# A change to a kernel

A Trainium2 kernel in Tile. Each change is traced through the code before it is run; then its result is given, and at the end why.

## The kernel

This version passes the check below.

~~~python
from collections import deque
from contextlib import ExitStack
import concourse.bass as bass
import concourse.tile as tile
from concourse import mybir
from concourse._compat import with_exitstack
from concourse.masks import make_identity
F32 = mybir.dt.float32
BF16 = mybir.dt.bfloat16
I32 = mybir.dt.int32
AF = mybir.ActivationFunctionType
ALU = mybir.AluOpType
AX = mybir.AxisListType
PSUM = bass.MemoryType.PSUM
P = 128
HEADS = 16
HD = 16
PAD = 32
HPG = 4
NG = HEADS // HPG
ICW = 512
EPS = 1e-5
NEG = -1e30
QBLK = 32
MBITS = 3
def merge(*lists):
    items = []
    for n, units in enumerate(lists):
        for i, u in enumerate(units):
            items.append(((i + 0.5) / len(units), n, u))
    items.sort(key=lambda t: t[:2])
    return [u for _, _, u in items]
@with_exitstack
def kernel_body(
    ctx: ExitStack,
    tc: tile.TileContext,
    x: bass.AP,
    mem: bass.AP,
    wq: bass.AP,
    wkv: bass.AP,
    wout: bass.AP,
    bout: bass.AP,
    w_fc: bass.AP,
    b_fc: bass.AP,
    w_proj: bass.AP,
    b_proj: bass.AP,
    out: bass.AP,
):
    nc = tc.nc
    B, N, D = x.shape
    M = mem.shape[1]
    HID = w_fc.shape[0]
    NT = N // P
    TT = B * NT
    KC = D // P
    HC = HID // P
    scale = HD ** -0.5
    xf = x.flatten_outer_dims()
    of = out.flatten_outer_dims()
    const = ctx.enter_context(tc.tile_pool(name="const", bufs=1))
    small = ctx.enter_context(tc.tile_pool(name="small", bufs=4))
    x_all = const.tile([P, TT, D], F32, name="x_all")
    for b in range(B):
        for half in range(2):
            t0 = b * NT + half * NT // 2
            nc.sync.dma_start(
                out=x_all[:, t0 : t0 + NT // 2, :],
                in_=xf[t0 * P : (t0 + NT // 2) * P, :].rearrange("(t p) d -> p t d", p=P),
            )
    ctx_sb = const.tile([M, B, D], F32, name="ctx_sb")
    nc.scalar.dma_start(out=ctx_sb, in_=mem.rearrange("b m d -> m b d"))
    ident = const.tile([P, P], F32, name="ident")
    make_identity(nc, ident)
    identb = const.tile([P, P], BF16, name="identb")
    nc.vector.tensor_copy(identb, ident)
    mask_q = const.tile([P, P], BF16, name="mask_q")
    nc.gpsimd.memset(mask_q, 0.0)
    nc.gpsimd.affine_select(
        out=mask_q, in_=mask_q, compare_op=ALU.is_ge, fill=NEG, base=0,
        pattern=[[-1, P]], channel_multiplier=1,
    )
    mask_k = const.tile([P, P], BF16, name="mask_k")
    nc.gpsimd.memset(mask_k, 0.0)
    nc.gpsimd.affine_select(
        out=mask_k, in_=mask_k, compare_op=ALU.is_ge, fill=NEG, base=0,
        pattern=[[1, P]], channel_multiplier=-1,
    )
    ident4 = ident.rearrange("p (c r) -> p c r", r=PAD)
    onerow = const.tile([P, 1], F32, name="onerow")
    nc.vector.tensor_reduce(onerow, ident4[:, :, HD], axis=AX.X, op=ALU.add)
    pick = const.tile([P, NG, HEADS], F32, name="pick")
    nc.gpsimd.memset(pick, 0.0)
    for g in range(NG):
        nc.vector.tensor_copy(pick[:, g, g * HPG : (g + 1) * HPG], ident4[:, :, HD])
    spread = const.tile([HEADS, HEADS, PAD], F32, name="spread")
    nc.vector.tensor_copy(
        spread, ident[0:HEADS, 0:HEADS].unsqueeze(2).broadcast_to([HEADS, HEADS, PAD])
    )
    ones3 = const.tile([3, P], BF16, name="ones3")
    nc.gpsimd.memset(ones3, 1.0)
    wqp = const.tile([P, KC, HEADS, PAD], F32, name="wqp")
    wkp = const.tile([P, KC, HEADS, PAD], F32, name="wkp")
    wv = const.tile([P, KC, D], F32, name="wv")
    wop = const.tile([P, NG, D], F32, name="wop")
    nc.gpsimd.memset(wqp, 0.0)
    nc.gpsimd.memset(wkp, 0.0)
    nc.gpsimd.memset(wop, 0.0)
    for c in range(HPG):
        nc.scalar.dma_start(
            out=wop[c * PAD : c * PAD + HD, :, :],
            in_=wout.rearrange("(g c d) n -> c d g n", c=HPG, d=HD)[c],
        )
    nc.scalar.dma_start(out=wv, in_=wkv[:, D : 2 * D].rearrange("(k p) n -> p k n", p=P))
    NBIAS = 2 * D + HID
    bias3 = const.tile([3, NBIAS], BF16, name="bias3")
    with tc.tile_pool(name="load", bufs=1) as load:
        wq_sb = load.tile([P, KC, D], F32, name="wq_sb")
        nc.scalar.dma_start(out=wq_sb, in_=wq.rearrange("(k p) n -> p k n", p=P))
        wk_sb = load.tile([P, KC, D], F32, name="wk_sb")
        nc.scalar.dma_start(out=wk_sb, in_=wkv[:, 0:D].rearrange("(k p) n -> p k n", p=P))
        for k in range(KC):
            nc.gpsimd.tensor_copy(
                wqp[:, k, :, 0:HD], wq_sb[:, k, :].rearrange("p (h d) -> p h d", d=HD)
            )
            nc.gpsimd.tensor_copy(
                wkp[:, k, :, 0:HD], wk_sb[:, k, :].rearrange("p (h d) -> p h d", d=HD)
            )
        braw = load.tile([3, NBIAS], F32, name="braw")
        nc.scalar.dma_start(out=braw[:, 0:D], in_=bout.partition_broadcast(3))
        nc.scalar.dma_start(out=braw[:, D : 2 * D], in_=b_proj.partition_broadcast(3))
        nc.scalar.dma_start(out=braw[:, 2 * D :], in_=b_fc.partition_broadcast(3))
        bacc_ = load.tile([3, NBIAS], F32, name="bacc_")
        for r in range(3):
            part = load.tile([3, NBIAS], BF16, name=f"part{r}")
            nc.vector.tensor_copy(part, braw)
            if r == 0:
                nc.vector.tensor_scalar(bacc_, part, ident[0:3, 0:1], None, ALU.mult)
            else:
                nc.vector.scalar_tensor_tensor(
                    bacc_ if r < 2 else bias3, part, ident[0:3, r : r + 1], bacc_, ALU.mult, ALU.add
                )
            if r < 2:
                nc.vector.tensor_sub(braw, braw, part)
    B_OUT, B_PROJ, B_FC = 0, D, 2 * D
    wfcT = const.tile([P, KC, HID], BF16, name="wfcT")
    wprT = const.tile([P, HC, D], BF16, name="wprT")
    def stats(t, mv):
        st = small.tile([P, 6], F32, name="st")
        nc.vector.bn_stats(st, x_all[:, t, :])
        nc.vector.bn_aggr(mv[:, t, :], st)
    def inv_std(mv, rstd, t0, t1):
        n = t1 - t0
        v = small.tile([P, n], F32, name="v")
        nc.vector.tensor_scalar(v, mv[:, t0:t1, 1], EPS, None, ALU.add)
        s = small.tile([P, n], F32, name="s")
        nc.scalar.activation(s, v, AF.Sqrt)
        y = small.tile([P, n], F32, name="y")
        nc.vector.reciprocal(y, s)
        e = small.tile([P, n], F32, name="e")
        nc.vector.tensor_mul(e, y, y)
        nc.vector.tensor_mul(e, e, v)
        nc.vector.tensor_scalar(e, e, -0.5, 1.5, ALU.mult, ALU.add)
        nc.vector.tensor_mul(rstd[:, t0:t1], y, e)
    def block_quant(pool, src, n, dst):
        nb = n // QBLK
        src3 = src.rearrange("p (n k) -> p n k", k=QBLK)
        amax = small.tile([P, nb], F32, name=f"amax{n}")
        nc.vector.tensor_reduce(amax, src3, axis=AX.X, op=ALU.max, apply_absolute_value=True)
        mag = small.tile([P, nb], F32, name=f"mag{n}")
        nc.vector.tensor_scalar(
            mag.bitcast(I32), amax.bitcast(I32), 0x7F800000, 0x00400000,
            ALU.bitwise_and, ALU.bitwise_or,
        )
        nc.vector.tensor_scalar(
            mag, mag, 1.5 * 2.0 ** -126, 2.0 ** (23 - MBITS), ALU.max, ALU.mult
        )
        magb = mag.unsqueeze(2).broadcast_to([P, nb, QBLK])
        up = pool.tile([P, n], F32, name=f"up{n}")
        up3 = up.rearrange("p (n k) -> p n k", k=QBLK)
        nc.vector.tensor_tensor(up3, src3, magb, ALU.add)
        nc.gpsimd.tensor_tensor(
            dst.rearrange("p (n k) -> p n k", k=QBLK), up3, magb, ALU.subtract
        )
    mv1 = const.tile([P, TT, 2], F32, name="mv1")
    rstd1 = const.tile([P, TT], F32, name="rstd1")
    for b in range(B):
        for t in range(b * NT, (b + 1) * NT):
            stats(t, mv1)
        inv_std(mv1, rstd1, b * NT, (b + 1) * NT)
    mv2 = const.tile([P, TT, 2], F32, name="mv2")
    rstd2 = const.tile([P, TT], F32, name="rstd2")
    with ExitStack() as actx:
        ap = lambda name, bufs, **kw: actx.enter_context(tc.tile_pool(name=name, bufs=bufs, **kw))
        keep = ap("keep", 1)
        xtp = ap("xtp", 2)
        qkp = ap("qkp", 2)
        osp = ap("osp", 2)
        work = ap("work", 3)
        wst = ap("wst", 2)
        ps_st = ap("ps_st", 2, space=PSUM)
        ps_av = ap("ps_av", 1, space=PSUM)
        ps_s = ap("ps_s", 3, space=PSUM)
        NJ = NT + 1
        vaugs = [keep.tile([P, NJ, HEADS, PAD], F32, name=f"vaug{i}") for i in range(2)]
        mpads = [keep.tile([P, NT, HPG, PAD], F32, name=f"mpad{i}") for i in range(2)]
        for i in range(2):
            nc.gpsimd.memset(mpads[i], 0.0)
            nc.gpsimd.memset(vaugs[i], 0.0)
            nc.gpsimd.memset(vaugs[i][:, :, :, HD : HD + 1], 1.0)
        def s_tile(shape, dtype=F32):
            return ps_s.tile(shape, dtype, tag="s", name="s_ps")
        xT, cT, qT, kT, o_sb = {}, {}, {}, {}, {}
        def norm_unit(b, it):
            def emit():
                if it == 0:
                    xT[b] = xtp.tile([P, KC, N], F32, name="xT")
                t = b * NT + it
                xh = work.tile([P, D], F32, name="xh")
                nc.vector.tensor_scalar(
                    xh, x_all[:, t, :], mv1[:, t, 0:1], rstd1[:, t : t + 1],
                    ALU.subtract, ALU.mult,
                )
                tp = s_tile([P, KC, P])
                for k in range(KC):
                    nc.tensor.transpose(tp[:, k, :], xh[:, k * P : (k + 1) * P], ident)
                nc.scalar.copy(xT[b][:, :, it * P : (it + 1) * P], tp)
            return emit
        def mem_unit(b):
            def emit():
                cT[b] = xtp.tile([P, KC, M], F32, name="cT")
                tp = s_tile([P, KC, M])
                for k in range(KC):
                    nc.tensor.transpose(
                        tp[:, k, :], ctx_sb[:, b, k * P : (k + 1) * P], ident[0:M, 0:M]
                    )
                nc.scalar.copy(cT[b], tp)
            return emit
        def v_unit(b, jt):
            def emit():
                src, nj = (cT[b], M) if jt == NT else (xT[b][:, :, jt * P : (jt + 1) * P], P)
                vp = s_tile([P, D])
                for k in range(KC):
                    nc.tensor.matmul(
                        vp[:nj, :], src[:, k, :], wv[:, k, :], start=(k == 0), stop=(k == KC - 1)
                    )
                nc.scalar.copy(
                    vaugs[b % 2][:nj, jt, :, 0:HD],
                    vp[:nj, :].rearrange("p (h d) -> p h d", d=HD),
                )
            return emit
        def qk_unit(b, g, which, part):
            def emit():
                key = (b, g)
                if part == 0:
                    if which == "q":
                        qT[key] = qkp.tile([P, N], F32, name="qT")
                    else:
                        kT[key] = qkp.tile([P, N + M], F32, name="kT")
                w = wqp if which == "q" else wkp
                lo, n, src = (N, M, cT[b]) if part == 2 else (
                    part * ICW, ICW, xT[b][:, :, part * ICW : (part + 1) * ICW])
                pp = s_tile([P, ICW])
                for k in range(KC):
                    nc.tensor.matmul(
                        pp[:, :n],
                        w[:, k, g * HPG : (g + 1) * HPG, :].rearrange("p h d -> p (h d)"),
                        src[:, k, :],
                        start=(k == 0),
                        stop=(k == KC - 1),
                    )
                if which == "q":
                    nc.scalar.copy(qT[key][:, lo : lo + n], pp[:, :n])
                else:
                    nc.scalar.activation(
                        kT[key][:, lo : lo + n], pp[:, :n], AF.Identity, bias=onerow
                    )
            return emit
        def chunks(it):
            end = (it + 1) * P
            spans = [[lo, min(lo + ICW, end)] for lo in range(0, end, ICW)]
            if spans[-1][1] - spans[-1][0] + M <= ICW:
                mem_at = len(spans) - 1
            else:
                lo, hi = spans[-1]
                spans[-1:] = [[lo, hi - P], [hi - P, hi]]
                mem_at = len(spans) - 1
            return [(lo, hi, i == mem_at) for i, (lo, hi) in enumerate(spans)]
        mxs = {}
        def max_unit(b, g, it, ci, c):
            spans = chunks(it)
            lo, hi, with_mem = spans[ci]
            many = len(spans) > 1
            def emit():
                q, k = qT[b, g], kT[b, g]
                mpad = mpads[(b * NG + g) % 2]
                if many and ci == 0 and c == 0:
                    mxs[b, g, it] = small.tile([P, HPG, len(spans)], F32, name=f"mx{len(spans)}")
                rows = slice(c * PAD, (c + 1) * PAD)
                lhsT = q[rows, it * P : (it + 1) * P]
                w = hi - lo
                sp = s_tile([P, ICW])
                diag = hi == (it + 1) * P
                nc.tensor.matmul(
                    sp[:, 0:w], lhsT, k[rows, lo:hi], start=True, stop=not (diag or with_mem)
                )
                if with_mem:
                    nc.tensor.matmul(
                        sp[:, w : w + M], lhsT, k[rows, N : N + M], start=False, stop=not diag
                    )
                if diag:
                    nc.tensor.matmul(sp[:, w - P : w], identb, mask_q, start=False, stop=True)
                tot = w + (M if with_mem else 0)
                if many:
                    nc.vector.tensor_reduce(
                        mxs[b, g, it][:, c, ci : ci + 1], sp[:, 0:tot], axis=AX.X, op=ALU.max
                    )
                    if ci == len(spans) - 1 and c == HPG - 1:
                        nc.vector.tensor_reduce(
                            mpad[:, it, :, HD], mxs.pop((b, g, it)), axis=AX.X, op=ALU.max,
                            negate=True,
                        )
                else:
                    nc.vector.tensor_reduce(
                        mpad[:, it, c, HD : HD + 1], sp[:, 0:tot], axis=AX.X, op=ALU.max,
                        negate=True,
                    )
            return emit
        def put_max_unit(b, g, half):
            def emit():
                mpad = mpads[(b * NG + g) % 2]
                tp = s_tile([P, ICW])
                for i in range(ICW // P):
                    nc.tensor.transpose(
                        tp[:, i * P : (i + 1) * P],
                        mpad[:, half * (ICW // P) + i, :, :].rearrange("p c r -> p (c r)"),
                        ident,
                    )
                cols = qT[b, g][:, half * ICW : (half + 1) * ICW]
                nc.vector.tensor_add(cols, cols, tp)
            return emit
        def pre_units(kk):
            b, g = divmod(kk, NG)
            units = []
            if g == 0:
                units.append(mem_unit(b))
                units += [norm_unit(b, it) for it in range(NT)]
                units += [v_unit(b, jt) for jt in range(NJ)]
            units += [qk_unit(b, g, "k", p) for p in range(3)]
            units += [qk_unit(b, g, "q", p) for p in range(2)]
            half = None
            for it in range(NT):
                for ci in range(len(chunks(it))):
                    units += [max_unit(b, g, it, ci, c) for c in range(HPG)]
                if half is not None:
                    units.append(half)
                    half = None
                if it % (ICW // P) == ICW // P - 1:
                    half = put_max_unit(b, g, it // (ICW // P))
            units.append(half)
            return units
        late = deque()
        av = {}
        def score_unit(b, g, ic, n, js, pair):
            jt = js[n]
            def emit():
                q, k = qT[b, g], kT[b, g]
                if (b, g, ic, pair) == (b, 0, 0, 0) and n == 0:
                    o_sb[b] = osp.tile([P, NG, N], F32, name="o_sb")
                nj = M if jt == NT else P
                j0 = N if jt == NT else jt * P
                i0 = ic * ICW if jt == NT else max(jt * P, ic * ICW)
                off = i0 - ic * ICW
                w = ICW - off
                diag = jt != NT and jt * P >= ic * ICW
                st = ps_st.tile([P, 2, ICW], F32, name="st_ps")
                for e in range(2):
                    c = pair * 2 + e
                    rows = slice(c * PAD, (c + 1) * PAD)
                    nc.tensor.matmul(
                        st[:nj, e, :w], k[rows, j0 : j0 + nj], q[rows, i0 : i0 + w],
                        start=True, stop=not diag,
                    )
                if diag:
                    for e in range(2):
                        nc.tensor.matmul(st[:, e, 0:P], identb, mask_k, start=False, stop=True)
                pt = work.tile([P, 2, ICW], F32, name="pt")
                nc.scalar.activation(pt[:nj, :, :w], st[:nj, :, :w], AF.Exp, scale=scale)
                def times_v():
                    if n == 0 and pair == 0:
                        av[b, g, ic] = ps_av.tile([P, ICW], F32, name="av_ps")
                    acc = av[b, g, ic]
                    for e in range(2):
                        c = pair * 2 + e
                        nc.tensor.matmul(
                            acc[c * PAD : (c + 1) * PAD, off:],
                            vaugs[b % 2][:nj, jt, g * HPG + c, :],
                            pt[:nj, e, :w],
                            start=(n == 0),
                            stop=(n == len(js) - 1),
                        )
                    if n == len(js) - 1 and pair == 1:
                        nc.scalar.copy(
                            o_sb[b][:, g, ic * ICW : (ic + 1) * ICW], av.pop((b, g, ic))
                        )
                late.append(times_v)
                while len(late) > 2:
                    late.popleft()()
            return emit
        def main_units(kk):
            b, g = divmod(kk, NG)
            units = []
            for ic in range(N // ICW):
                js = list(range((ic + 1) * ICW // P)) + [NT]
                for n in range(len(js)):
                    units += [score_unit(b, g, ic, n, js, pair) for pair in range(2)]
            return units
        recips = {}
        def sums_unit(b, ic):
            def emit():
                cols = slice(ic * ICW, (ic + 1) * ICW)
                sp = s_tile([P, ICW])
                for g in range(NG):
                    nc.tensor.matmul(
                        sp[:HEADS, :], pick[:, g, :], o_sb[b][:, g, cols],
                        start=(g == 0), stop=(g == NG - 1),
                    )
                recips[b, ic] = work.tile([HEADS, ICW], F32, name="rs")
                nc.vector.reciprocal(recips[b, ic], sp[:HEADS, :])
            return emit
        def divide_unit(b, ic, g):
            def emit():
                cols = slice(ic * ICW, (ic + 1) * ICW)
                rp = s_tile([P, ICW])
                nc.tensor.matmul(
                    rp,
                    spread[:, g * HPG : (g + 1) * HPG, :].rearrange("p h r -> p (h r)"),
                    recips[b, ic],
                    start=True,
                    stop=True,
                )
                nc.vector.tensor_mul(o_sb[b][:, g, cols], o_sb[b][:, g, cols], rp)
            return emit
        def wout_unit(b, it):
            def emit():
                t = b * NT + it
                yp = s_tile([P, D])
                for g in range(NG):
                    nc.tensor.matmul(
                        yp, o_sb[b][:, g, it * P : (it + 1) * P], wop[:, g, :],
                        start=(g == 0), stop=False,
                    )
                nc.tensor.matmul(yp, ones3, bias3[:, B_OUT : B_OUT + D], start=False, stop=True)
                nc.vector.tensor_add(x_all[:, t, :], x_all[:, t, :], yp)
                stats(t, mv2)
            return emit
        def end_units(b):
            units = []
            for ic in range(N // ICW):
                units.append(sums_unit(b, ic))
            for ic in range(N // ICW):
                units += [divide_unit(b, ic, g) for g in range(NG)]
                units += [wout_unit(b, ic * ICW // P + i) for i in range(ICW // P)]
            return units
        def wfc_unit(r):
            def emit():
                w = wst.tile([P, D], F32, name="wf")
                nc.sync.dma_start(out=w, in_=w_fc[r * P : (r + 1) * P, :])
                wb = wst.tile([P, D], BF16, name="wfb")
                block_quant(wst, w, D, wb)
                tp = s_tile([P, KC, P], BF16)
                for k in range(KC):
                    nc.tensor.transpose(tp[:, k, :], wb[:, k * P : (k + 1) * P], identb)
                nc.vector.tensor_copy(wfcT[:, :, r * P : (r + 1) * P], tp)
            return emit
        def wpr_unit(r, q):
            def emit():
                w = wst.tile([P, D], F32, name="wf")
                nc.sync.dma_start(
                    out=w, in_=w_proj[r * P : (r + 1) * P, q * D : (q + 1) * D]
                )
                wb = wst.tile([P, D], BF16, name="wfb")
                block_quant(wst, w, D, wb)
                tp = s_tile([P, KC, P], BF16)
                for k in range(KC):
                    nc.tensor.transpose(tp[:, k, :], wb[:, k * P : (k + 1) * P], identb)
                nc.vector.tensor_copy(
                    wprT[:, q * KC : (q + 1) * KC, r * P : (r + 1) * P], tp
                )
            return emit
        w_units = [wfc_unit(r) for r in range(HID // P)]
        w_units += [wpr_unit(r, q) for r in range(D // P) for q in range(HID // D)]
        last = B * NG - 1
        for u in pre_units(0):
            u()
        for kk in range(last + 1):
            b, g = divmod(kk, NG)
            extra = []
            if g == 0 and b > 0:
                extra = end_units(b - 1)
            elif b == 0 and g > 0:
                n = -(-len(w_units) // (NG - 1))
                extra = w_units[(g - 1) * n : g * n]
            for u in merge(main_units(kk), pre_units(kk + 1) if kk < last else [], extra):
                u()
        while late:
            late.popleft()()
        for u in end_units(B - 1):
            u()
    inv_std(mv2, rstd2, 0, TT)
    ffn = ctx.enter_context(tc.tile_pool(name="ffn", bufs=3))
    ps_h = ctx.enter_context(tc.tile_pool(name="ps_h", bufs=2, space=PSUM))
    ps_t = ctx.enter_context(tc.tile_pool(name="ps_t", bufs=1, space=PSUM))
    ps_y = ctx.enter_context(tc.tile_pool(name="ps_y", bufs=2, space=PSUM))
    xqT, hq = {}, {}
    def in_unit(t):
        xh = ffn.tile([P, D], F32, name="xh2")
        nc.vector.tensor_scalar(
            xh, x_all[:, t, :], mv2[:, t, 0:1], rstd2[:, t : t + 1], ALU.subtract, ALU.mult
        )
        xq = ffn.tile([P, D], BF16, name="xq")
        block_quant(ffn, xh, D, xq)
        tp = ps_t.tile([P, KC, P], BF16, name="xt_ps")
        for k in range(KC):
            nc.tensor.transpose(tp[:, k, :], xq[:, k * P : (k + 1) * P], identb)
        xqT[t] = ffn.tile([P, KC, P], BF16, name="xqT")
        nc.scalar.copy(xqT[t], tp)
    def hid_unit(t):
        hp = ps_h.tile([P, HID], F32, name="h_ps")
        src = xqT.pop(t)
        for n in range(HID // ICW):
            cols = slice(n * ICW, (n + 1) * ICW)
            for k in range(KC):
                nc.tensor.matmul(
                    hp[:, cols], src[:, k, :], wfcT[:, k, cols], start=(k == 0), stop=False
                )
            nc.tensor.matmul(
                hp[:, cols], ones3, bias3[:, B_FC + n * ICW : B_FC + (n + 1) * ICW],
                start=False, stop=True,
            )
        h = ffn.tile([P, HID], F32, name="h")
        nc.scalar.activation(h, hp, AF.Gelu)
        hq[t] = ffn.tile([P, HID], BF16, name="hq")
        block_quant(ffn, h, HID, hq[t])
    def out_unit(t):
        src = hq.pop(t)
        tp = ps_t.tile([P, HC, P], BF16, name="ht_ps")
        for k in range(HC):
            nc.tensor.transpose(tp[:, k, :], src[:, k * P : (k + 1) * P], identb)
        hT = ffn.tile([P, HC, P], BF16, name="hT")
        nc.scalar.copy(hT, tp)
        yp = ps_y.tile([P, D], F32, name="y_ps")
        for k in range(HC):
            nc.tensor.matmul(yp, hT[:, k, :], wprT[:, k, :], start=(k == 0), stop=False)
        nc.tensor.matmul(yp, ones3, bias3[:, B_PROJ : B_PROJ + D], start=False, stop=True)
        y = ffn.tile([P, D], F32, name="y_sb")
        nc.vector.tensor_add(y, x_all[:, t, :], yp)
        nc.sync.dma_start(out=of[t * P : (t + 1) * P, :], in_=y)
    for t in range(TT + 2):
        if t < TT:
            in_unit(t)
        if 1 <= t <= TT:
            hid_unit(t - 1)
        if t >= 2:
            out_unit(t - 2)
_INS = [
    "x", "ctx_1024", "L0_xattn_Wq", "L0_xattn_Wkv", "L0_xattn_Wout", "L0_xattn_bout",
    "L0_ffn_w_fc", "L0_ffn_b_fc", "L0_ffn_w_proj", "L0_ffn_b_proj",
]
_OUTS = [((4, 1024, 256), "float32")]
def kernel(**inputs):
    import numpy as _np
    import concourse.bacc as _bacc
    import concourse.tile as _tile
    from concourse import mybir as _mybir
    from concourse.bass_utils import run_bass_kernel_spmd as _run
    nc = _bacc.Bacc("TRN2", target_bir_lowering=False, num_devices=1)
    arrays, args = {}, []
    for name in _INS:
        a = _np.ascontiguousarray(inputs[name])
        arrays[f"in_{name}_dram"] = a
        args.append(nc.dram_tensor(f"in_{name}_dram", a.shape, _mybir.dt.from_np(a.dtype), kind="ExternalInput").ap())
    for i, (shape, dtype) in enumerate(_OUTS):
        dt = _mybir.dt.from_np(_np.dtype(dtype))
        args.append(nc.dram_tensor(f"out_{i}_dram", shape, dt, kind="ExternalOutput").ap())
    with _tile.TileContext(nc) as tc:
        kernel_body(tc, *args)
    r = _run(nc, [arrays], core_ids=[0])
    got = tuple(r.results[0][f"out_{i}_dram"] for i in range(len(_OUTS)))
    return got[0]
~~~

## The check

Each version is built for the chip and then run in the instruction-level simulator with its race detector on. The run must end, and the outputs must be finite and agree with the reference within bounds. A version can fail by a data race, a semaphore race, a deadlock, NaN or inf, wrong values, a read of memory that it has not written, or a refusal by the build. The simulator fills memory that was never written with NaN and refuses most reads of bytes that still belong to an earlier tile. Tile gives a tile its slot at its first write; tiles of one tag take their slots in the order in which the code first writes them, while other ready work may be reordered; a deadlock over slots is found when the kernel is built.

## Change 1, to the kernel above

~~~diff
--- before.py
+++ after.py
@@ -73,21 +73,16 @@
     make_identity(nc, ident)
     identb = const.tile([P, P], BF16, name="identb")
     nc.vector.tensor_copy(identb, ident)
-    mask_q = const.tile([P, P], BF16, name="mask_q")
-    nc.gpsimd.memset(mask_q, 0.0)
+    ZW = ICW - P
+    tri = const.tile([P, ICW], F32, name="tri")
+    nc.gpsimd.memset(tri, 0.0)
     nc.gpsimd.affine_select(
-        out=mask_q, in_=mask_q, compare_op=ALU.is_ge, fill=NEG, base=0,
+        out=tri[:, ZW:], in_=tri[:, ZW:], compare_op=ALU.is_ge, fill=NEG, base=0,
         pattern=[[-1, P]], channel_multiplier=1,
     )
-    mask_k = const.tile([P, P], BF16, name="mask_k")
-    nc.gpsimd.memset(mask_k, 0.0)
-    nc.gpsimd.affine_select(
-        out=mask_k, in_=mask_k, compare_op=ALU.is_ge, fill=NEG, base=0,
-        pattern=[[1, P]], channel_multiplier=-1,
-    )
     ident4 = ident.rearrange("p (c r) -> p c r", r=PAD)
-    onerow = const.tile([P, 1], F32, name="onerow")
-    nc.vector.tensor_reduce(onerow, ident4[:, :, HD], axis=AX.X, op=ALU.add)
+    negrow = const.tile([P, 1], F32, name="negrow")
+    nc.vector.tensor_reduce(negrow, ident4[:, :, HD], axis=AX.X, op=ALU.add, negate=True)
     pick = const.tile([P, NG, HEADS], F32, name="pick")
     nc.gpsimd.memset(pick, 0.0)
     for g in range(NG):
@@ -193,27 +188,32 @@
         ap = lambda name, bufs, **kw: actx.enter_context(tc.tile_pool(name=name, bufs=bufs, **kw))
         keep = ap("keep", 1)
         xtp = ap("xtp", 2)
-        qkp = ap("qkp", 2)
-        osp = ap("osp", 2)
-        work = ap("work", 3)
+        qkp = ap("qkp", 3)
+        osp = ap("osp", 3)
+        work = ap("work", 2)
+        ptp = ap("ptp", 7)
         wst = ap("wst", 2)
         ps_st = ap("ps_st", 2, space=PSUM)
         ps_av = ap("ps_av", 1, space=PSUM)
         ps_s = ap("ps_s", 3, space=PSUM)
-        NJ = NT + 1
-        vaugs = [keep.tile([P, NJ, HEADS, PAD], F32, name=f"vaug{i}") for i in range(2)]
+        actx.enter_context(tc.manual_schedule())
+        KEYS = M + N
+        NJ = -(-KEYS // P)
+        NIC = N // ICW
+        VW = HD + 1
+        vaugs = [
+            keep.tile([P, NJ, HEADS * VW + PAD - VW], F32, name=f"vaug{i}") for i in range(2)
+        ]
         mpads = [keep.tile([P, NT, HPG, PAD], F32, name=f"mpad{i}") for i in range(2)]
         for i in range(2):
             nc.gpsimd.memset(mpads[i], 0.0)
-            nc.gpsimd.memset(vaugs[i], 0.0)
-            nc.gpsimd.memset(vaugs[i][:, :, :, HD : HD + 1], 1.0)
+            nc.gpsimd.memset(vaugs[i], 1.0)
+        junk = keep.tile([P, ICW], BF16, name="junk")
         def s_tile(shape, dtype=F32):
             return ps_s.tile(shape, dtype, tag="s", name="s_ps")
-        xT, cT, qT, kT, o_sb = {}, {}, {}, {}, {}
+        xT, qT, kT, o_sb = {}, {}, {}, {}
         def norm_unit(b, it):
             def emit():
-                if it == 0:
-                    xT[b] = xtp.tile([P, KC, N], F32, name="xT")
                 t = b * NT + it
                 xh = work.tile([P, D], F32, name="xh")
                 nc.vector.tensor_scalar(
@@ -223,28 +223,31 @@
                 tp = s_tile([P, KC, P])
                 for k in range(KC):
                     nc.tensor.transpose(tp[:, k, :], xh[:, k * P : (k + 1) * P], ident)
-                nc.scalar.copy(xT[b][:, :, it * P : (it + 1) * P], tp)
+                nc.scalar.copy(xT[b][:, :, M + it * P : M + (it + 1) * P], tp)
             return emit
         def mem_unit(b):
             def emit():
-                cT[b] = xtp.tile([P, KC, M], F32, name="cT")
+                xT[b] = xtp.tile([P, KC, KEYS], F32, name="xT")
                 tp = s_tile([P, KC, M])
                 for k in range(KC):
                     nc.tensor.transpose(
                         tp[:, k, :], ctx_sb[:, b, k * P : (k + 1) * P], ident[0:M, 0:M]
                     )
-                nc.scalar.copy(cT[b], tp)
+                nc.scalar.copy(xT[b][:, :, 0:M], tp)
             return emit
         def v_unit(b, jt):
             def emit():
-                src, nj = (cT[b], M) if jt == NT else (xT[b][:, :, jt * P : (jt + 1) * P], P)
+                nj = min(P, KEYS - jt * P)
                 vp = s_tile([P, D])
                 for k in range(KC):
                     nc.tensor.matmul(
-                        vp[:nj, :], src[:, k, :], wv[:, k, :], start=(k == 0), stop=(k == KC - 1)
+                        vp[:nj, :], xT[b][:, k, jt * P : jt * P + nj], wv[:, k, :],
+                        start=(k == 0), stop=(k == KC - 1),
                     )
                 nc.scalar.copy(
-                    vaugs[b % 2][:nj, jt, :, 0:HD],
+                    vaugs[b % 2][:nj, jt, 0 : HEADS * VW].rearrange(
+                        "p (h d) -> p h d", d=VW
+                    )[:, :, 0:HD],
                     vp[:nj, :].rearrange("p (h d) -> p h d", d=HD),
                 )
             return emit
@@ -255,16 +258,16 @@
                     if which == "q":
                         qT[key] = qkp.tile([P, N], F32, name="qT")
                     else:
-                        kT[key] = qkp.tile([P, N + M], F32, name="kT")
-                w = wqp if which == "q" else wkp
-                lo, n, src = (N, M, cT[b]) if part == 2 else (
-                    part * ICW, ICW, xT[b][:, :, part * ICW : (part + 1) * ICW])
+                        kT[key] = qkp.tile([P, KEYS], F32, name="kT")
+                w, first, total = (wqp, M, N) if which == "q" else (wkp, 0, KEYS)
+                lo = part * ICW
+                n = min(ICW, total - lo)
                 pp = s_tile([P, ICW])
                 for k in range(KC):
                     nc.tensor.matmul(
                         pp[:, :n],
                         w[:, k, g * HPG : (g + 1) * HPG, :].rearrange("p h d -> p (h d)"),
-                        src[:, k, :],
+                        xT[b][:, k, first + lo : first + lo + n],
                         start=(k == 0),
                         stop=(k == KC - 1),
                     )
@@ -272,156 +275,135 @@
                     nc.scalar.copy(qT[key][:, lo : lo + n], pp[:, :n])
                 else:
                     nc.scalar.activation(
-                        kT[key][:, lo : lo + n], pp[:, :n], AF.Identity, bias=onerow
+                        kT[key][:, lo : lo + n], pp[:, :n], AF.Identity, bias=negrow
                     )
             return emit
-        def chunks(it):
-            end = (it + 1) * P
-            spans = [[lo, min(lo + ICW, end)] for lo in range(0, end, ICW)]
-            if spans[-1][1] - spans[-1][0] + M <= ICW:
-                mem_at = len(spans) - 1
+        def batch_units(b):
+            return [mem_unit(b)] + [norm_unit(b, it) for it in range(NT)]
+        def v_units(b):
+            return [v_unit(b, jt) for jt in range(NJ)]
+        def proj_units(kk):
+            b, g = divmod(kk, NG)
+            units = [qk_unit(b, g, "k", p) for p in range(-(-KEYS // ICW))]
+            return units + [qk_unit(b, g, "q", p) for p in range(NIC)]
+        def max_pieces():
+            pieces = []
+            for it in range(NT):
+                n = M + (it + 1) * P
+                many = -(-n // ICW)
+                step = -(-n // (2 * many)) * 2
+                cuts = [min(i * step, n) for i in range(many + 1)]
+                pieces += [(it, cuts[i], cuts[i + 1], i, many) for i in range(many)]
+            return pieces
+        mxs = {}
+        def max_matmul(kk, piece, c):
+            b, g = divmod(kk, NG)
+            it, lo, hi, _, _ = piece
+            rows = slice(c * PAD, (c + 1) * PAD)
+            sp = s_tile([P, ICW])
+            nc.tensor.matmul(
+                sp[:, 0 : hi - lo], qT[b, g][rows, it * P : (it + 1) * P], kT[b, g][rows, lo:hi],
+                start=True, stop=True,
+            )
+            return sp
+        def max_reduce(kk, piece, c, sp):
+            it, lo, hi, i, many = piece
+            w = hi - lo
+            if i == 0:
+                before = -3.0e38
             else:
-                lo, hi = spans[-1]
-                spans[-1:] = [[lo, hi - P], [hi - P, hi]]
-                mem_at = len(spans) - 1
-            return [(lo, hi, i == mem_at) for i, (lo, hi) in enumerate(spans)]
-        mxs = {}
-        def max_unit(b, g, it, ci, c):
-            spans = chunks(it)
-            lo, hi, with_mem = spans[ci]
-            many = len(spans) > 1
-            def emit():
-                q, k = qT[b, g], kT[b, g]
-                mpad = mpads[(b * NG + g) % 2]
-                if many and ci == 0 and c == 0:
-                    mxs[b, g, it] = small.tile([P, HPG, len(spans)], F32, name=f"mx{len(spans)}")
-                rows = slice(c * PAD, (c + 1) * PAD)
-                lhsT = q[rows, it * P : (it + 1) * P]
-                w = hi - lo
-                sp = s_tile([P, ICW])
-                diag = hi == (it + 1) * P
-                nc.tensor.matmul(
-                    sp[:, 0:w], lhsT, k[rows, lo:hi], start=True, stop=not (diag or with_mem)
-                )
-                if with_mem:
+                before = mxs[kk, it, c][:, i - 1 : i]
+            if i == many - 1:
+                into = mpads[kk % 2][:, it, c, HD : HD + 1]
+                mask = tri[:, ICW - w : ICW]
+            else:
+                if i == 0:
+                    mxs[kk, it, c] = small.tile([P, 2], F32, name="mx", bufs=8)
+                into = mxs[kk, it, c][:, i : i + 1]
+                mask = tri[:, 0:w]
+            if i == 0 and many > 1:
+                nc.vector.tensor_reduce(into, sp[:, 0:w], axis=AX.X, op=ALU.max)
+            else:
+                nc.vector.tensor_tensor_reduce(
+                    junk[:, 0:w], sp[:, 0:w], mask, 1.0, before, ALU.add, ALU.max, into
+                )
+        def put_max(kk, half):
+            b, g = divmod(kk, NG)
+            tp = s_tile([P, ICW])
+            for i in range(ICW // P):
+                nc.tensor.transpose(
+                    tp[:, i * P : (i + 1) * P],
+                    mpads[kk % 2][:, half * (ICW // P) + i, :, :].rearrange("p c r -> p (c r)"),
+                    ident,
+                )
+            cols = qT[b, g][:, half * ICW : (half + 1) * ICW]
+            nc.vector.tensor_add(cols, cols, tp)
+        def score_pieces():
+            pieces = []
+            for ic in range(NIC):
+                for t in range(NJ):
+                    i0 = max(0, t * P - M, ic * ICW)
+                    if i0 < (ic + 1) * ICW:
+                        pieces.append((t, ic, i0, (ic + 1) * ICW))
+            return pieces
+        PIECES = score_pieces()
+        LAST = {ic: max(n for n, p in enumerate(PIECES) if p[1] == ic) for ic in range(NIC)}
+        pts, av = {}, {}
+        def score_matmul(kk, n, c, st, e):
+            b, g = divmod(kk, NG)
+            t, ic, i0, i1 = PIECES[n]
+            nj = min(P, KEYS - t * P)
+            rows = slice(c * PAD, (c + 1) * PAD)
+            nc.tensor.matmul(
+                st[:nj, e, : i1 - i0], kT[b, g][rows, t * P : t * P + nj], qT[b, g][rows, i0:i1],
+                start=True, stop=True,
+            )
+        def score_exp(kk, n, pair, st):
+            t, ic, i0, i1 = PIECES[n]
+            nj = min(P, KEYS - t * P)
+            w = i1 - i0
+            pt = ptp.tile([P, 2, ICW], F32, name="pt")
+            nc.scalar.activation(pt[:nj, :, :w], st[:nj, :, :w], AF.Exp, scale=scale)
+            base = i0 - (t * P - M)
+            behind = min(w, nj - 1 - base)
+            if behind > 0:
+                nc.gpsimd.affine_select(
+                    out=pt[:nj, :, :behind], in_=pt[:nj, :, :behind], compare_op=ALU.is_ge,
+                    fill=0.0, base=base, pattern=[[0, 2], [1, behind]], channel_multiplier=-1,
+                )
+            pts[kk, n, pair] = pt
+        def times_v(kk, n, part):
+            b, g = divmod(kk, NG)
+            t, ic, i0, i1 = PIECES[n]
+            nj = min(P, KEYS - t * P)
+            w = i1 - i0
+            cut = w // 4 * 2 if w >= ICW // 2 else w
+            lo, hi = (0, cut) if part == 0 else (cut, w)
+            if t == 0 and part == 0:
+                if g == 0:
+                    o_sb[b, ic] = osp.tile([P, NG, ICW], F32, name="o_sb")
+                av[kk, ic] = ps_av.tile([P, ICW], F32, name="av_ps")
+            acc = av[kk, ic]
+            off = i0 - ic * ICW
+            if lo < hi:
+                for c in range(HPG):
                     nc.tensor.matmul(
-                        sp[:, w : w + M], lhsT, k[rows, N : N + M], start=False, stop=not diag
+                        acc[c * PAD : (c + 1) * PAD, off + lo : off + hi],
+                        vaugs[b % 2][:nj, t, (g * HPG + c) * VW : (g * HPG + c) * VW + PAD],
+                        pts[kk, n, c // 2][:nj, c % 2, lo:hi],
+                        start=(t == 0 and part == 0),
+                        stop=(n == LAST[ic]),
+                        skip_group_check=True,
                     )
-                if diag:
-                    nc.tensor.matmul(sp[:, w - P : w], identb, mask_q, start=False, stop=True)
-                tot = w + (M if with_mem else 0)
-                if many:
-                    nc.vector.tensor_reduce(
-                        mxs[b, g, it][:, c, ci : ci + 1], sp[:, 0:tot], axis=AX.X, op=ALU.max
-                    )
-                    if ci == len(spans) - 1 and c == HPG - 1:
-                        nc.vector.tensor_reduce(
-                            mpad[:, it, :, HD], mxs.pop((b, g, it)), axis=AX.X, op=ALU.max,
-                            negate=True,
-                        )
-                else:
-                    nc.vector.tensor_reduce(
-                        mpad[:, it, c, HD : HD + 1], sp[:, 0:tot], axis=AX.X, op=ALU.max,
-                        negate=True,
-                    )
-            return emit
-        def put_max_unit(b, g, half):
-            def emit():
-                mpad = mpads[(b * NG + g) % 2]
-                tp = s_tile([P, ICW])
-                for i in range(ICW // P):
-                    nc.tensor.transpose(
-                        tp[:, i * P : (i + 1) * P],
-                        mpad[:, half * (ICW // P) + i, :, :].rearrange("p c r -> p (c r)"),
-                        ident,
-                    )
-                cols = qT[b, g][:, half * ICW : (half + 1) * ICW]
-                nc.vector.tensor_add(cols, cols, tp)
-            return emit
-        def pre_units(kk):
-            b, g = divmod(kk, NG)
-            units = []
-            if g == 0:
-                units.append(mem_unit(b))
-                units += [norm_unit(b, it) for it in range(NT)]
-                units += [v_unit(b, jt) for jt in range(NJ)]
-            units += [qk_unit(b, g, "k", p) for p in range(3)]
-            units += [qk_unit(b, g, "q", p) for p in range(2)]
-            half = None
-            for it in range(NT):
-                for ci in range(len(chunks(it))):
-                    units += [max_unit(b, g, it, ci, c) for c in range(HPG)]
-                if half is not None:
-                    units.append(half)
-                    half = None
-                if it % (ICW // P) == ICW // P - 1:
-                    half = put_max_unit(b, g, it // (ICW // P))
-            units.append(half)
-            return units
-        late = deque()
-        av = {}
-        def score_unit(b, g, ic, n, js, pair):
-            jt = js[n]
-            def emit():
-                q, k = qT[b, g], kT[b, g]
-                if (b, g, ic, pair) == (b, 0, 0, 0) and n == 0:
-                    o_sb[b] = osp.tile([P, NG, N], F32, name="o_sb")
-                nj = M if jt == NT else P
-                j0 = N if jt == NT else jt * P
-                i0 = ic * ICW if jt == NT else max(jt * P, ic * ICW)
-                off = i0 - ic * ICW
-                w = ICW - off
-                diag = jt != NT and jt * P >= ic * ICW
-                st = ps_st.tile([P, 2, ICW], F32, name="st_ps")
-                for e in range(2):
-                    c = pair * 2 + e
-                    rows = slice(c * PAD, (c + 1) * PAD)
-                    nc.tensor.matmul(
-                        st[:nj, e, :w], k[rows, j0 : j0 + nj], q[rows, i0 : i0 + w],
-                        start=True, stop=not diag,
-                    )
-                if diag:
-                    for e in range(2):
-                        nc.tensor.matmul(st[:, e, 0:P], identb, mask_k, start=False, stop=True)
-                pt = work.tile([P, 2, ICW], F32, name="pt")
-                nc.scalar.activation(pt[:nj, :, :w], st[:nj, :, :w], AF.Exp, scale=scale)
-                def times_v():
-                    if n == 0 and pair == 0:
-                        av[b, g, ic] = ps_av.tile([P, ICW], F32, name="av_ps")
-                    acc = av[b, g, ic]
-                    for e in range(2):
-                        c = pair * 2 + e
-                        nc.tensor.matmul(
-                            acc[c * PAD : (c + 1) * PAD, off:],
-                            vaugs[b % 2][:nj, jt, g * HPG + c, :],
-                            pt[:nj, e, :w],
-                            start=(n == 0),
-                            stop=(n == len(js) - 1),
-                        )
-                    if n == len(js) - 1 and pair == 1:
-                        nc.scalar.copy(
-                            o_sb[b][:, g, ic * ICW : (ic + 1) * ICW], av.pop((b, g, ic))
-                        )
-                late.append(times_v)
-                while len(late) > 2:
-                    late.popleft()()
-            return emit
-        def main_units(kk):
-            b, g = divmod(kk, NG)
-            units = []
-            for ic in range(N // ICW):
-                js = list(range((ic + 1) * ICW // P)) + [NT]
-                for n in range(len(js)):
-                    units += [score_unit(b, g, ic, n, js, pair) for pair in range(2)]
-            return units
+            if n == LAST[ic] and part == 1:
+                nc.scalar.copy(o_sb[b, ic][:, g, :], av.pop((kk, ic)))
         recips = {}
         def sums_unit(b, ic):
             def emit():
-                cols = slice(ic * ICW, (ic + 1) * ICW)
                 sp = s_tile([P, ICW])
                 for g in range(NG):
                     nc.tensor.matmul(
-                        sp[:HEADS, :], pick[:, g, :], o_sb[b][:, g, cols],
+                        sp[:HEADS, :], pick[:, g, :], o_sb[b, ic][:, g, :],
                         start=(g == 0), stop=(g == NG - 1),
                     )
                 recips[b, ic] = work.tile([HEADS, ICW], F32, name="rs")
@@ -429,7 +411,6 @@
             return emit
         def divide_unit(b, ic, g):
             def emit():
-                cols = slice(ic * ICW, (ic + 1) * ICW)
                 rp = s_tile([P, ICW])
                 nc.tensor.matmul(
                     rp,
@@ -438,7 +419,7 @@
                     start=True,
                     stop=True,
                 )
-                nc.vector.tensor_mul(o_sb[b][:, g, cols], o_sb[b][:, g, cols], rp)
+                nc.vector.tensor_mul(o_sb[b, ic][:, g, :], o_sb[b, ic][:, g, :], rp)
             return emit
         def wout_unit(b, it):
             def emit():
@@ -446,7 +427,8 @@
                 yp = s_tile([P, D])
                 for g in range(NG):
                     nc.tensor.matmul(
-                        yp, o_sb[b][:, g, it * P : (it + 1) * P], wop[:, g, :],
+                        yp, o_sb[b, it * P // ICW][:, g, it * P % ICW : it * P % ICW + P],
+                        wop[:, g, :],
                         start=(g == 0), stop=False,
                     )
                 nc.tensor.matmul(yp, ones3, bias3[:, B_OUT : B_OUT + D], start=False, stop=True)
@@ -455,55 +437,103 @@
             return emit
         def end_units(b):
             units = []
-            for ic in range(N // ICW):
+            for ic in range(NIC):
                 units.append(sums_unit(b, ic))
-            for ic in range(N // ICW):
                 units += [divide_unit(b, ic, g) for g in range(NG)]
                 units += [wout_unit(b, ic * ICW // P + i) for i in range(ICW // P)]
             return units
-        def wfc_unit(r):
+        def weight_unit(src, into):
             def emit():
                 w = wst.tile([P, D], F32, name="wf")
-                nc.sync.dma_start(out=w, in_=w_fc[r * P : (r + 1) * P, :])
+                nc.sync.dma_start(out=w, in_=src)
                 wb = wst.tile([P, D], BF16, name="wfb")
                 block_quant(wst, w, D, wb)
                 tp = s_tile([P, KC, P], BF16)
                 for k in range(KC):
                     nc.tensor.transpose(tp[:, k, :], wb[:, k * P : (k + 1) * P], identb)
-                nc.vector.tensor_copy(wfcT[:, :, r * P : (r + 1) * P], tp)
-            return emit
-        def wpr_unit(r, q):
-            def emit():
-                w = wst.tile([P, D], F32, name="wf")
-                nc.sync.dma_start(
-                    out=w, in_=w_proj[r * P : (r + 1) * P, q * D : (q + 1) * D]
-                )
-                wb = wst.tile([P, D], BF16, name="wfb")
-                block_quant(wst, w, D, wb)
-                tp = s_tile([P, KC, P], BF16)
-                for k in range(KC):
-                    nc.tensor.transpose(tp[:, k, :], wb[:, k * P : (k + 1) * P], identb)
-                nc.vector.tensor_copy(
-                    wprT[:, q * KC : (q + 1) * KC, r * P : (r + 1) * P], tp
-                )
-            return emit
-        w_units = [wfc_unit(r) for r in range(HID // P)]
-        w_units += [wpr_unit(r, q) for r in range(D // P) for q in range(HID // D)]
+                nc.scalar.copy(into, tp)
+            return emit
+        w_units = [
+            weight_unit(w_fc[r * P : (r + 1) * P, :], wfcT[:, :, r * P : (r + 1) * P])
+            for r in range(HID // P)
+        ]
+        w_units += [
+            weight_unit(
+                w_proj[r * P : (r + 1) * P, q * D : (q + 1) * D],
+                wprT[:, q * KC : (q + 1) * KC, r * P : (r + 1) * P],
+            )
+            for r in range(D // P) for q in range(HID // D)
+        ]
+        MAXP = max_pieces()
+        assert len(MAXP) == len(PIECES)
+        STEPS = len(PIECES)
+        HALF_AT = max(n for n, p in enumerate(MAXP) if p[0] < ICW // P)
+        LAG = 2
+        late = deque()
+        def half_step(kk, n, pair):
+            other = 1 - pair
+            tops, st = [], None
+            has_max, has_main = kk + 1 < B * NG, kk >= 0
+            if has_main:
+                st = ps_st.tile([P, 2, ICW], F32, name="st_ps")
+            for e in range(2):
+                if has_max:
+                    tops.append(max_matmul(kk + 1, MAXP[n], pair * 2 + e))
+                if has_main:
+                    score_matmul(kk, n, other * 2 + e, st, e)
+            for e, sp in enumerate(tops):
+                max_reduce(kk + 1, MAXP[n], pair * 2 + e, sp)
+            if has_main:
+                score_exp(kk, n, other, st)
+        def run(kk, extras):
+            todo = deque(extras)
+            spots = 2 * STEPS
+            share = 0.0
+            for n in range(STEPS):
+                for pair in range(2):
+                    half_step(kk, n, pair)
+                    if len(late) > LAG - 1:
+                        k2, n2 = late[0]
+                        times_v(k2, n2, pair)
+                        if pair:
+                            late.popleft()
+                    if n == 1 and pair == 0 and kk >= 0:
+                        put_max(kk, 1)
+                    if n == HALF_AT + 2 and pair == 0 and kk + 1 < B * NG:
+                        put_max(kk + 1, 0)
+                    share += len(extras) / spots
+                    while todo and len(extras) - len(todo) < share - 1e-6:
+                        todo.popleft()()
+                if kk >= 0:
+                    late.append((kk, n))
+            while todo:
+                todo.popleft()()
         last = B * NG - 1
-        for u in pre_units(0):
+        for u in batch_units(0) + proj_units(0):
             u()
+        run(-1, v_units(0) + proj_units(1))
         for kk in range(last + 1):
             b, g = divmod(kk, NG)
-            extra = []
-            if g == 0 and b > 0:
-                extra = end_units(b - 1)
-            elif b == 0 and g > 0:
-                n = -(-len(w_units) // (NG - 1))
-                extra = w_units[(g - 1) * n : g * n]
-            for u in merge(main_units(kk), pre_units(kk + 1) if kk < last else [], extra):
-                u()
+            extras = end_units(b - 1) if g == 0 and b > 0 else []
+            if b + 1 < B:
+                units = batch_units(b + 1)
+                if g == 0:
+                    extras += units[:5]
+                elif g == 1:
+                    extras += units[5:]
+                else:
+                    vs = v_units(b + 1)
+                    extras += vs[:5] if g == 2 else vs[5:]
+            if b == 0:
+                n = -(-len(w_units) // NG)
+                extras += w_units[g * n : (g + 1) * n]
+            if kk + 2 <= last:
+                extras += proj_units(kk + 2)
+            run(kk, extras)
         while late:
-            late.popleft()()
+            k2, n2 = late.popleft()
+            times_v(k2, n2, 0)
+            times_v(k2, n2, 1)
         for u in end_units(B - 1):
             u()
     inv_std(mv2, rstd2, 0, TT)
~~~

### Trace

1. The hunks in order.
 - Masks: `mask_q`/`mask_k` give way to `tri` [128,512] F32. `onerow` becomes `negrow`, with `negate=True`.
 - Pools: `qkp` 3, `osp` 3, `work` 2, new `ptp` 7. `manual_schedule` is entered. `vaugs` packs heads at 17 columns. `junk` is new.
 - `mem_unit`, `norm_unit`, `v_unit`, `qk_unit`: one `xT` of KEYS = M+N columns, memory first.
 - Max: `max_pieces`, `max_matmul`, `max_reduce` with `tensor_tensor_reduce`, tag "mx" with 8 bufs; `put_max`.
 - Scores: `PIECES`, `score_exp` with a GpSimd `affine_select` on `pt`, and `times_v` in two column parts.
 - `o_sb` is split per (b, ic), `end_units` is reordered, and the weight units copy on ScalarE.
 - Driver: `half_step`, `run`, `late`, extras.

2. Does `assert len(MAXP) == len(PIECES)` hold? M is not printed, but `ctx_sb` has M partitions, so M ≤ 128.
 - Max: it 0..2 have n = M+128..M+384 ≤ 512, one piece each. it 3..6 have two each, and it 7 (M+1024) has three. Sum 3+8+3 = 14.
 - Scores: for ic 0, t·128−M < 512 gives t 0..4, five. For ic 1, t 0..8, nine. Sum 14.
 The counts agree for every M from 1 to 128.

3. Is the max mask aligned? `tri[:, ZW:]` keeps p−j ≥ 0, with query as the row. The last piece ends at key M+(it+1)·128 and takes `tri[:, ICW - w : ICW]`, so its final 128 columns are the triangle. For it 0, w = M+128. The shortest last piece of it 7 is near n/3, above 128. Only it 7 has a middle piece, with `tri[:, 0:w]`. At M = 128 its step is 384 = ZW, just all zeros. The limit is met exactly, not crossed.

4. Is the sign right? The K projection adds −1 on rows 16, 48, 80, 112. `wqp` is zero there, so the query row is 0 during the max and adds nothing. `mpads` now holds +max, `put_max` adds it to q, and the product is −max. The two negations match.

5. `tensor_tensor_reduce(junk, sp, mask, 1.0, before, ALU.add, ALU.max, into)`: is it legal? It has one PSUM tensor and one SBUF tensor. The Trainium skill's PSUM page allows a VectorE instruction at most one PSUM tensor input, so this holds. `before` is a constant or a [128,1] F32 column. It differs from `into`: for it 7, col 0 feeds col 1, which feeds `mpads`. `small.tile([P, 2])` has both columns. `junk` is BF16, but the reduction is a max into F32, and any rounding of the shift cancels when the row is divided by its own sum. The argument order cannot be checked from the printed lines.

6. Score mask. For key t·128−M+p and query i0+j, `base = i0 - (t*P - M)` with step −1 per partition keeps base+j−p ≥ 0. At t=4, ic=0: i0 = 512−M, base 0, w = M, all inside `behind`. At t=4, ic=1: base M, `behind` = 127−M, skipped if not positive. Memory keys have negative positions and stay. The operand is SBUF, legal for GpSimd. Could Exp of future keys overflow? The shift uses only allowed keys. Overflow needs an excess near 88/0.25 = 352, with layer-normed queries. The weights are not printed, so only a small doubt stays. `fill=0.0` replaces these values rather than multiplying them.

7. Accumulation in `times_v`. For t=0, w=512 gives cut 256. Part 0 has start=True on columns 0:256, part 1 start=False on 256:512. Does part 1 add onto stale data? By the skill's PSUM page the first matmul clears bits of the whole bank in its quadrant, so part 1 overwrites. Each c owns one quadrant, so its start leaves the other heads' bits alone. Later t values add everywhere. t=4, ic=0 has w=M<256: part 0 takes all, part 1 issues only the copy.

8. Packed V. The slice starts at h·17 and has 32 columns. Head 15 ends at 255+32 = 287, the row's exact width. Column 16 stays 1.0 from the memset, since `v_unit` writes 0:16 of each 17. Output rows 17..31 hold the next head's finite values, or for head 15 sums over the 1.0 left by the memset. `wop` is zero there and `pick` selects only row 16. Closed.

9. Driver order by hand.
 - run(-1): maxima of 0, `put_max(0,0)` at n=6. `HALF_AT` is 4, since it 3 is pieces 3 and 4.
 - run(0): scores n=0..4 use q columns 0:512, `put_max(0,1)` comes at n=1, and columns 512: are first read at n=5.
 - `late` after run 0 holds n=12, 13. They are processed at n=0 and n=1 of run 1; the last copy to `o_sb` is at n=1, pair 1.
 - run(4): extras are 18+5+5 = 28 over 28 spots. `sums_unit(0,1)` is index 9, at n=4, after the copy. Index 0 reads ic 0, complete since run 3's n=6.
 - Batch 1: `xT[1]` is finished in run 1, `proj_units(4)` runs in run 2, V in runs 2 and 3, before run 4.
 Each producer precedes its reader.

10. Slots, with manual order taken as code order; its inner behaviour is not printed.
 - `pt`: steps n−2, n−1, n keep 6 of 7; n−2 is free after part 1.
 - "s": two held in `half_step`, third free; both are reduced before `put_max` or an extra.
 - `ps_av` 1: copy at n=6 pair 1, next first write at n=7 pair 0; across runs, copy n=1, next write n=2.
 - "mx": four per it, so 8 cover two its.
 - `qkp` 3: the tile of kk+2 replaces kk−1, whose score reads ended in run kk−1.
 - `osp` 3: (1,1) is first written in run 5 over (0,0), read last in run 4. (1,0) takes the third slot.
 No allocation waits on something issued after it.

11. Banks: `ps_st` 4, `ps_av` 1, `ps_s` 3, total 8. Max and score matmuls of different row tiles go to separate tiles, and `st[:, e]` fills one bank per e, so different row tiles never have live tiles in one bank.

12. SBUF bytes per partition, with HID 1024 (it fits the `ffn` PSUM banks) and M=64 for arithmetic. const 68640; small 3456+256; keep 20672+8192+1024; xtp 17408; qkp 25344; osp 24576; work 6144; ptp 28672; wst 5120. Sum 209504 against about 208 KiB. M=128 adds 64·28 = 1792, giving 211296. It fits, about where the earlier layout stood (209696 at M=64).

13. No fault was found. The riskiest new access is part 1 of `times_v` with start=False on columns never written in that tile, closed by `start=(t == 0 and part == 0)` clearing the bank's bits. Remaining doubts are the builder's signature for the fused reduce and the tight SBUF. The forecast is a pass.

Verdict before the run: it passes the check (chance of passing: 82 in 100).

### Result

The version passed the check. It also gave the right result on a Trainium2 chip.

## Why change 1 passed

A near version read memory that it had not written, or went out of bounds:

~~~text
RuntimeError: Attempt to read data for sbuf tensor o_sb_5364 (id: 667) accessed memory that's potentially conflicting with
  - o_sb_2999 (line 384, id: 419)
~~~

From that version to this one:

~~~diff
--- before.py
+++ after.py
@@ -440,5 +440,4 @@
             for ic in range(NIC):
                 units.append(sums_unit(b, ic))
-            for ic in range(NIC):
                 units += [divide_unit(b, ic, g) for g in range(NG)]
                 units += [wout_unit(b, ic * ICW // P + i) for i in range(ICW // P)]
@@ -516,5 +515,5 @@
         for kk in range(last + 1):
             b, g = divmod(kk, NG)
-            extras = []
+            extras = end_units(b - 1) if g == 0 and b > 0 else []
             if b + 1 < B:
                 units = batch_units(b + 1)
@@ -526,6 +525,4 @@
                     vs = v_units(b + 1)
                     extras += vs[:5] if g == 2 else vs[5:]
-            if g == 0 and b > 0:
-                extras += end_units(b - 1)
             if b == 0:
                 n = -(-len(w_units) // NG)
~~~

The tightest place is `sums_unit(b, 1)`, which reads all four groups of `o_sb[b, 1]`. The g = 3 part is copied late: `late` carries piece 13 into the next run, so `nc.scalar.copy(o_sb[b, ic][:, g, :], ...)` is issued at n = 1, pair 1. A read issued earlier finds nothing written there.

In run 12 the extras are `end_units(2)` and `proj_units(14)`, 18 + 5 = 23 over 28 spots. The near version emitted both sums first, so `sums_unit(2, 1)` had index 1. The share reaches 1.64 at the second spot, so it was issued at n = 0, pair 1, before that copy. The g = 3 bytes still belonged to an earlier tile of the slot, which is what the message reports. By slot rotation the pair is likely (2,1) over (1,0); the message gives only the names.

Here the merged `for ic` loop puts the second sums at index 9. In run 12 it is issued at spot 11, n = 5, pair 0; in runs 4 and 8 at n = 4, pair 1. The rule, that bytes of an earlier tile may not be read, comes from the check and the message; the order comes from the code. On the chip such a read would likely use stale data: not run.

The trace in hindsight. The forecast was right. Step 9 decided it: it placed `sums_unit(0,1)` at index 9, "at n=4, after the copy", with the copy at n = 1, pair 1. It counted run 4 only; run 12, with 23 extras and no batch units, is where the near version breaks, and the trace did not work it. There the same index gives n = 5, so the conclusion carries over. Step 12 rested on assumed HID 1024 and M = 64; the pass settles that the space fits. It also settles the signature of `tensor_tensor_reduce`, that this order builds and runs under `manual_schedule` (not how that works inside), and, for the inputs tested, the overflow doubt of step 6.

To carry over. When work is spread over a software-pipelined loop in manual order, compute the issue spot of every consumer against the delayed last producer in each distinct run, including the last batch where the list of extras is shorter.
